# A change to a kernel

A Trainium2 kernel in raw Bass. Each change is traced through the code before it is run; then its result is given, and at the end why.

## The inputs

The reference program's inputs, by name, type and shape:

~~~text
L0_attn_x: float32 [16, 256, 128]
L0_attn_Wq: float32 [128, 128]
L0_attn_Wk: float32 [128, 128]
L0_attn_Wv: float32 [128, 128]
L0_attn_Wbeta: float32 [64, 128]
L0_attn_bbeta: float32 [64]
L0_attn_Wmix: float32 [64, 128]
L0_attn_bmix: float32 [64]
L0_attn_Wout: float32 [128, 128]
L0_attn_bout: float32 [128]
L0_attn_ln_g: float32 [128]
L0_attn_ln_b: float32 [128]
L0_ffn_Wr: float32 [8, 128]
L0_ffn_W1: float32 [8, 128, 512]
L0_ffn_b1: float32 [8, 512]
L0_ffn_W2: float32 [8, 512, 128]
L0_ffn_b2: float32 [8, 128]
L0_ffn_fw1: float32 [128, 512]
L0_ffn_fb1: float32 [512]
L0_ffn_fw2: float32 [512, 128]
L0_ffn_fb2: float32 [128]
L1_attn_decay: float32 [16]
L1_attn_Wq: float32 [128, 128]
L1_attn_Wv: float32 [128, 128]
L1_attn_Wg: float32 [128, 128]
L1_attn_Wo: float32 [128, 128]
L1_attn_ln_gamma: float32 [128]
L1_attn_ln_beta: float32 [128]
L1_ffn_wqkv: float32 [2, 128, 1536]
L1_ffn_q_scale: float32 [2, 64]
L1_ffn_k_scale: float32 [2, 64]
L1_ffn_wo: float32 [2, 512, 128]
L1_ffn_ln_g: float32 [2, 128]
L1_ffn_ln_b: float32 [2, 128]
L1_ffn_w1: float32 [2, 128, 682]
L1_ffn_b1: float32 [2, 682]
L1_ffn_w2: float32 [2, 341, 128]
L1_ffn_b2: float32 [2, 128]
~~~

## The kernel

This version passes the check below. Parts that the changes do not touch are left out, as marked.

~~~python
from collections import namedtuple
from contextlib import ExitStack
import concourse.bass as bass
from concourse import mybir
F32 = mybir.dt.float32
BF16 = mybir.dt.bfloat16
F32R = mybir.dt.float32r
ALU = mybir.AluOpType
ACT = mybir.ActivationFunctionType
AX = mybir.AxisListType
P = 128
NSEQ, SEQ = 16, 256
T = NSEQ * SEQ
CH = 512
NCH = T // CH
SPC = CH // SEQ
# ... lines 17 to 26 left out
DEPTH, HEADS, DH, WIN = 2, 8, 64, 64
INNER = HEADS * DH
NB = INNER // P
# ... lines 30 to 39 left out
def chunk(c):
    return bass.ds(c * CH, CH)
class Kernel:
    def __init__(self, nc, dram, out, ctx):
        self.nc, self.dram, self.out, self.ctx = nc, dram, out, ctx
        self.started, self.turned, self.stored, self.weights_in = (
            ctx.enter_context(nc.semaphore(n)) for n in ("started", "tiles_turned", "tiles_stored", "weights_in"))
# ... lines 47 to 50 left out
        self.ps = [ctx.enter_context(nc.psum_tensor(f"bank{i}", [P, CH], F32)) for i in range(8)]
# ... lines 52 to 67 left out
    k.XT = k.sb("XT", [P, T])
    k.H = k.sb("H", [P, T + CH])
# ... lines 70 to 78 left out
def store(k):
    nc = k.nc
    of = k.out.rearrange("b t d -> (b t) d").rearrange("(n p) d -> p n d", p=P)
    with ExitStack() as ctx:
        tok = k.sb("tok_out", [P, NT, P], ctx=ctx)
        sem = lambda n: ctx.enter_context(nc.semaphore(n))
        total, written = map(sem, ("total", "y_written"))
# ... lines 86 to 88 left out
        def _(dve):
            for q in range(NCH):
                cols = slice(q * CH, (q + 1) * CH)
                nc.vector.tensor_tensor(k.XT[:, cols], k.XT[:, cols], k.H[:, cols], ALU.add).then_inc(total, 1)
        @block.tensor
        def _(pe):
            for n in range(NT):
# ... lines 96 to 98 left out
                t = nc.tensor.transpose(k.ps[(n // 4) % 2][:, (n % 4) * P:(n % 4 + 1) * P],
                                        k.XT[:, n * P:(n + 1) * P], k.const["ident"][:])
# ... lines 101 to 103 left out
        def _(act):
            for q in range(NCH):
                act.wait_ge(turned, q + 1)
                nc.scalar.activation(tok[:, 4 * q:4 * q + 4, :], k.ps[q % 2][:].rearrange("p (a b) -> p a b", a=4),
                                     ACT.Copy).then_inc(copied, 1)
# ... lines 109 to 114 left out
EARLY = 24
ROW = P + 2
Routes = namedtuple("Routes", "lg pr oh1 oh2 oh val eq mx sm rs p1 p2 v over one fb slot elig")
# ... lines 118 to 124 left out
def route_chances(dve, x, n, step):
    step(dve.tensor_reduce(x.sm, x.pr, AX.X, ALU.add))
    step(dve.reciprocal(x.rs, x.sm))
    step(dve.tensor_tensor(x.pr, x.pr, wide_column(x.rs, n), ALU.mult))
def route_top_value(k, dve, x, n, n0, step, top):
    index = k.const["iota8"][:, n0:n0 + n, :]
    step(dve.tensor_reduce(top, x.pr, AX.X, ALU.max))
    step(dve.tensor_tensor(x.eq, x.pr, wide_column(top, n), ALU.is_equal))
    step(dve.tensor_tensor(x.val, x.eq, index, ALU.mult))
# ... lines 134 to 137 left out
def route_top(k, dve, x, n, n0, step, top, hot):
    route_top_value(k, dve, x, n, n0, step, top)
    route_top_place(k, dve, x, n, n0, step, hot)
def eligible(nc, x, e, n, before, elig_r):
    nc.vector.tensor_tensor(x.elig, x.oh[:, :, e], x.fb, ALU.is_gt).then_inc(elig_r, 1)
    nc.vector.wait_ge(elig_r, 2 * e + 1)
    nc.vector.tensor_tensor_scan(before[:, 1:n + 1], x.one, x.elig, 0.0, ALU.mult, ALU.add).then_inc(elig_r, 1)
# ... lines 145 to 148 left out
def share_sum(dve, x, step):
    step(dve.tensor_tensor(x.sm, x.p1, x.p2, ALU.add))
    step(dve.tensor_scalar(x.sm, x.sm, 1e-9, None, ALU.max))
def share_out(k, dve, x, n, n0, step):
    tiles = slice(n0, n0 + n)
    step(dve.reciprocal(x.rs, x.sm))
    dve.tensor_tensor(k.share[:, 0, tiles], x.p1, x.rs, ALU.mult)
    return dve.tensor_tensor(k.share[:, 1, tiles], x.p2, x.rs, ALU.mult)
def late_logits(k, n):
    at = (n - EARLY) * NE
    return k.nc.tensor.matmul(k.ps[7][:, at:at + NE], k.H[:, n * P:(n + 1) * P], k.const["wr"][:], start=True, stop=True)
# ... lines 160 to 163 left out
def route_places(k, dve, x, n, n0, bank, step, placed):
    tiles = slice(n0, n0 + n)
    step(dve.tensor_tensor(x.val, bank[:, 0:NE * n].rearrange("p (e n) -> p n e", n=n), k.const["slotbase"][:, tiles, :], ALU.add))
    for c, hot in enumerate((x.oh1, x.oh2)):
        step(dve.tensor_tensor(x.eq, x.val, hot, ALU.mult))
        step(dve.tensor_reduce(x.slot, x.eq, AX.X, ALU.add))
        dve.scalar_tensor_tensor(k.dst[:, c, tiles], x.fb, float(NE * CAP), x.slot, ALU.mult, ALU.add).then_inc(placed, 1)
        dve.wait_ge(placed, c + 1)
    step(dve.tensor_copy(k.fbb[:, tiles], x.fb))
def linear_attention(k, w):
    nc, ps = k.nc, k.ps
    with ExitStack() as big:
# ... lines 176 to 186 left out
        with ExitStack() as ctx:
# ... lines 188 to 192 left out
            sem = lambda n: ctx.enter_context(nc.semaphore(n))
            const_in = sem("const_in")
            k.first_spent = const_in.num
            ident_in, gate_in = sem("ident_in"), sem("gate_weights_in")
            x_in = [sem(f"x_in{q}") for q in range(NCH)]
            stats_r, mean_r, logged, rstd_r, normed, x_turned, x_kept, h_turned, h_kept = map(sem, (
                "tok_stats_r", "tok_mean_r", "tok_logged", "tok_rstd_r", "tok_normed_r", "x_turned", "x_kept", "h_turned", "h_kept"))
            diff, logits, gates, clipped, emptied, wout_mm = map(sem, (
# ... lines 201 to 225 left out
            def _(pe):
# ... lines 227 to 240 left out
                def gate(c):
# ... lines 242 to 245 left out
                    for m in range(M0):
                        nc.tensor.matmul(ps[bank + m][:], w["wbeta"][:, m, :], k.H[:, chunk(c)], start=True, stop=True)
                    nc.tensor.matmul(ps[bank + 2][:], wmixd[:], k.H[:, chunk(c)], start=True, stop=True).then_inc(logits, 1)
# ... lines 249 to 264 left out
                nc.tensor.matmul(ps[BH][:, 0:1], k.const["centre"][:], w["vec0"][:, 4:5], start=True, stop=True).then_inc(wout_mm, 1)
            @block.scalar
            def _(act):
                nc.scalar.preload_act_table_set(LNEXP)
                act.wait_ge(k.started, 1)
                def keep_input(q):
                    act.wait_ge(x_turned, q + 1)
                    nc.scalar.activation(k.XT[:, chunk(q)], ps[BX][:], ACT.Copy).then_inc(x_kept, 1)
                def root(q):
                    r = rs[:, 4 * q:4 * q + 4]
                    act.wait_ge(mean_r, q + 1)
                    nc.scalar.activation(r, mv[:, 4 * q:4 * q + 4, 1:2].rearrange("p n o -> p (n o)"), ACT.Ln,
                                         bias=k.eps[:, 0:1]).then_inc(logged, 1)
                    act.wait_ge(logged, q + 1)
                    nc.scalar.activation(r, r, ACT.Exp, scale=-0.5).then_inc(rstd_r, 1)
                for q in range(NCH):
                    keep_input(q)
                    root(q)
# ... lines 283 to 285 left out
                for c in range(NCH):
                    bank = gate_bank(c)
                    act.wait_ge(logits, c + 1)
                    for m in range(M0):
                        nc.scalar.activation(beta[m][:, chunk(c)], ps[bank + m][:], ACT.Sigmoid,
                                             bias=w["vec0"][:, m:m + 1]).then_inc(gates, 1)
                    nc.scalar.activation(mix(0, c), ps[bank + 2][:], ACT.Sigmoid, bias=bd[:, 0:1]).then_inc(gates, 1)
                    nc.scalar.activation(mix(1, c), ps[bank + 2][:], ACT.Sigmoid, bias=bd[:, 1:2],
                                         scale=-1.0).then_inc(gates, 1)
                act.wait_ge(k.weights_in, 16 * len(SCAN_WEIGHTS))
            @block.vector
            def _(dve):
                nc.vector.memset(k.H[:, T:T + CH], 0.0)
# ... lines 299 to 309 left out
                def scale(q):
# ... lines 311 to 314 left out
                def keep_normed(q):
                    dve.wait_ge(h_turned, q + 1)
                    nc.vector.tensor_copy(k.H[:, chunk(q)], ps[BH][:]).then_inc(h_kept, 1)
                def clip(c):
                    dve.wait_ge(gates, 4 * c + 2)
                    for m in range(M0):
                        nc.vector.tensor_scalar(beta[m][:, chunk(c)], beta[m][:, chunk(c)], BMIN, BMAX,
# ... lines 322 to 324 left out
                scale(0)
# ... lines 326 to 330 left out
                nc.vector.tensor_tensor(bd[:, 0:1], w["vec0"][:, 2:3], w["vec0"][:, 3:4], ALU.subtract).then_inc(diff, 1)
                nc.vector.tensor_tensor(bd[:, 1:2], w["vec0"][:, 3:4], w["vec0"][:, 2:3], ALU.subtract).then_inc(diff, 1)
                for q in range(1, NCH):
                    scale(q)
# ... lines 335 to 346 left out
        with ExitStack() as ctx:
            buf = lambda n: k.sb(n, [P, CH], ctx=ctx)
            ka, kb, qa, qb, ek, eq, phk, phq = map(buf, ("ka", "kb", "qa", "qb", "ek", "eq", "phk", "phq"))
# ... lines 350 to 354 left out
            spread = rounded("spread_r", [P, D0, P])
            phk_parts = [rounded(f"phk_{part}", [P, CH]) for part in ("hi", "lo")]
            share_parts = [[rounded(f"phq_share_{part}{m}", [P, CH]) for m in range(M0)] for part in ("hi", "lo")]
# ... lines 358 to 363 stand in the diff
            column = lambda i: spent[:, (6 * NE + i) * EARLY:(6 * NE + i + 1) * EARLY]
            late_cols = k.sb("route_cols", [P, 5, EARLY], ctx=ctx)
            oh = k.sb("oh_early", [P, EARLY, NE], ctx=ctx)
# ... lines 367 to 369 left out
            sem = lambda n: ctx.enter_context(nc.semaphore(n))
            (k_mm, q_mm, v_mm, u_mm, den_mm, p_mm, sum_mm, rot, rope_sum, exped, plus1, phi, v_sb, k_scan, u_done, s_scan,
             t_done, kp_done, ln_den, rden, shared, mixed_r, eps_set, spread_r, phk_hi, phk_lo, share_hi, share_lo) = map(sem, (
                 "k_mm", "q_mm", "v_mm", "u_mm", "den_mm", "p_mm", "sum_mm", "rot", "rope_sum", "exped", "plus1", "phi", "v_sb",
                 "k_scan", "u_done", "s_scan", "t_done", "kp_done", "ln_den", "rden", "phq_shared", "phq_mixed", "deps_set",
                 "spread_made", "phk_hi", "phk_lo", "share_hi", "share_lo"))
# ... lines 376 to 381 stand in the diff
            k.scan_spent = counted.num
            BK, BKS, BR, BV, BO = 0, 1, 2, 3, 7
            NS = 2 * D0
# ... lines 385 to 390 left out
                    sp.dma_start(k.ys[q * 8 * P:(q + 1) * 8 * P, :].rearrange("(p t) w -> p t w", p=P),
                                 empty[:, 0:8, 0:P]).then_inc(k.cleared, 16)
                sp.wait_ge(k.cleared, 16 * N_CLEAR)
# ... lines 394 to 405 stand in the diff
                    nc.tensor.matmul(ps[BK][:], w["wq0"][:], k.H[:, chunk(c)], start=True, stop=True)
                    nc.tensor.matmul(ps[BKS][:], w["wq0s"][:], k.H[:, chunk(c)], start=True, stop=True).then_inc(q_mm, 1)
                def values(c):
                    if c > 0:
                        pe.wait_ge(ln_den, 2 * c)
                    nc.tensor.matmul(ps[BR][:], w["wv0"][:], k.H[:, chunk(c)], start=True, stop=True).then_inc(v_mm, 1)
                def keys_spread(c, d):
# ... lines 413 to 415 left out
                    for part in range(2):
                        m = nc.tensor.matmul(ps[BV + d][:], spread[:, d, :], phk_parts[part][:], start=(part == 0), stop=(part == 1))
                    m.then_inc(u_mm, 1)
                def denominator(c, m):
                    if m == 0:
                        if c > 1:
                            pe.wait_ge(logged2, c - 1)
                        else:
                            pe.wait_ge(v_sb, c + 1)
                    else:
                        pe.wait_ge(ln_den, 2 * c + 1)
                    pe.wait_ge(kp_done, 2 * c + m + 1)
                    nc.tensor.matmul(ps[BR][:], w["headsum"][:], K[m][:], start=True, stop=True).then_inc(den_mm, 1)
                def queries_spread(c, i):
# ... lines 430 to 434 left out
                    for part in range(2):
                        m = nc.tensor.matmul(ps[BV + i % 4][:], spread[:, i // 2, :], share_parts[part][i % 2][:],
                                             start=(part == 0), stop=(part == 1))
                    m.then_inc(p_mm, 1)
                def summed(c, i):
                    pe.wait_ge(t_done, NS * c + i + 1)
                    if i == 0 and c > 0:
                        pe.wait_ge(z_done, c)
                    nc.tensor.matmul(ps[BO][:], wout[:], TT[i % 4][:], start=(i == 0), stop=(i == NS - 1)).then_inc(sum_mm, 1)
                def z_variance(c):
                    pe.wait_ge(squared1, c + 1)
# ... lines 446 to 452 stand in the diff
                def x_centre(c):
                    pe.wait_ge(resid, c + 1)
# ... lines 455 to 470 stand in the diff
                                             start=True, stop=True)
                    m.then_inc(lg_mm, 1)
# ... lines 473 to 479 stand in the diff
                                     start=False, stop=True).then_inc(counted, 1)
                def x_variance(c):
                    pe.wait_ge(squared2, c + 1)
                    pe.wait_ge(logged1, c + 1)
                    if c > 0:
                        pe.wait_ge(lg_sb, min(c, EARLY // 4))
                    nc.tensor.matmul(ps[BR][:], k.const["mean"][:], sq2[:], start=True, stop=True).then_inc(var2, 1)
                def turn_rows(q):
                    if q == 0:
                        pe.wait_ge(t_done, NS * NCH)
                        pe.wait_ge(normed2, EARLY // 4)
                    if q >= 4:
                        pe.wait_ge(tok_sb, q - 3)
                    for n in range(4 * q, 4 * q + 4):
                        t = nc.tensor.transpose(ps[BV + q % 4][:, (n % 4) * P:(n % 4 + 1) * P], k.H[:, n * P:(n + 1) * P],
# ... lines 495 to 529 stand in the diff
                        queries_spread(c, 5)
                        queries_spread(c, 6)
# ... lines 532 to 553 stand in the diff
                count_early(0)
                z_variance(c)
# ... lines 556 to 569 left out
                pe.wait_ge(z_done, NCH)
                pe.wait_ge(normed2, NCH - 1)
# ... lines 572 to 574 left out
            def _(act):
                nc.scalar.preload_act_table_set(LNEXP)
                act.wait_ge(eps_set, 1)
                def den_log(c, m):
                    act.wait_ge(den_mm, 2 * c + m + 1)
                    if c > 0:
                        act.wait_ge(shared, 2 * c + m - 1)
                    nc.scalar.activation(lden[m][:], ps[BR][:], ACT.Ln, bias=deps[:, 0:1]).then_inc(ln_den, 1)
                def inverse(c, m):
                    act.wait_ge(ln_den, 2 * c + m + 1)
                    nc.scalar.activation(lden[m][:], lden[m][:], ACT.Exp, scale=-1.0).then_inc(rden, 1)
                def share_high(c, m):
                    act.wait_ge(shared, 2 * c + m + 1)
                    if c > 0:
                        act.wait_ge(p_mm, NS * c + m - 1)
                    nc.scalar.activation(share_parts[0][m][:], mixed[m][:], ACT.Copy).then_inc(share_hi, 1)
                def key_high(c):
                    act.wait_ge(phi, 2 * c + 1)
                    if c > 0:
                        act.wait_ge(u_mm, 4 * c)
                    nc.scalar.activation(phk_parts[0][:], phk[:], ACT.Copy).then_inc(phk_hi, 1)
                def keep_values(c):
# ... lines 597 to 599 left out
                    nc.scalar.activation(vs[c % 2][:], ps[BR][:], ACT.Copy).then_inc(v_sb, 1)
                def exponent(c, which):
                    a, b, e = ((ka, kb, ek), (qa, qb, eq))[which]
                    act.wait_ge(rope_sum, 2 * c + 1 + which)
                    nc.scalar.activation(e[:], a[:], ACT.Exp).then_inc(exped, 1)
                    nc.scalar.activation(b[:], a[:], ACT.Copy, bias=1.0).then_inc(plus1, 1)
                def bias(c):
                    nc.scalar.activation(k.XT[:, chunk(c)], k.XT[:, chunk(c)], ACT.Identity, bias=w["vec0"][:, 6:7]).then_inc(biased, 1)
                def z_square(c):
                    act.wait_ge(z_done, c + 1)
                    nc.scalar.activation(sq1[:], z[:], ACT.Square).then_inc(squared1, 1)
                def keep_logits(c):
                    act.wait_ge(lg_mm, c + 1)
# ... lines 613 to 624 stand in the diff
                    if q == 0:
                        act.wait_ge(mixed_r, 2 * NCH)
                    act.wait_ge(turned, q + 1)
                    nc.scalar.activation(k.tok[:, 4 * q:4 * q + 4, 0:P], ps[BV + q % 4][:].rearrange("p (a b) -> p a b", a=4),
                                         ACT.Copy).then_inc(tok_sb, 1)
# ... lines 630 to 673 stand in the diff
            def _(dve):
                nc.vector.memset(deps[:], DEN_EPS).then_inc(eps_set, 1)
                nc.vector.tensor_copy(spread[:], w["spread"][:]).then_inc(spread_r, 1)
                nc.vector.memset(k.taken[:, :, 0:1], 0.0)
                cos, sin = w["rope0"][:, 0, :], w["rope0"][:, 1, :]
# ... lines 679 to 686 stand in the diff
                    dve.wait_ge(plus1, 2 * c + 1 + which)
                    if c > 0 and which == 0:
                        dve.wait_ge(phk_lo, c)
                    if c > 0 and which == 1:
                        dve.wait_ge(kp_done, 2 * c)
                        dve.wait_ge(mixed_r, 2 * c)
                    nc.vector.scalar_tensor_tensor(out[:], e[:], 1.0, x1[:], ALU.min, ALU.max).then_inc(phi, 1)
                def key_state(c, m):
                    dve.wait_ge(phi, 2 * c + 1)
                    if c > 0:
                        dve.wait_ge(den_mm, 2 * (c - 1) + m + 1)
                    nc.vector.tensor_tensor_scan(K[m][:], beta[m][:, chunk(c)], phk[:], 0.0, ALU.mult, ALU.add).then_inc(k_scan, 1)
                def outer(c, d):
                    dve.wait_ge(u_mm, 4 * c + d + 1)
                    dve.wait_ge(v_sb, c + 1)
                    nc.vector.tensor_tensor(ps[BV + d][:], ps[BV + d][:], vs[c % 2][:], ALU.mult).then_inc(u_done, 1)
                def state(c, i):
                    dve.wait_ge(u_done, 4 * c + i // 2 + 1)
                    nc.vector.tensor_tensor_scan(S[i][:], beta[i % 2][:, chunk(c)], ps[BV + i // 2][:], 0.0,
                                                 ALU.mult, ALU.add).then_inc(s_scan, 1)
                def term(c, i):
                    dve.wait_ge(p_mm, NS * c + i + 1)
                    dve.wait_ge(s_scan, NS * c + i + 1)
                    if NS * c + i >= 4:
                        dve.wait_ge(sum_mm, NS * c + i - 3)
# ... lines 712 to 720 stand in the diff
                    dve.wait_ge(biased, c + 1)
                    nc.vector.tensor_tensor(k.XT[:, chunk(c)], k.XT[:, chunk(c)], zg[:], ALU.add).then_inc(resid, 1)
                steps_done = [0]
                def step(ins):
                    steps_done[0] += 1
                    ins.then_inc(route_step, 1)
# ... lines 727 to 732 stand in the diff
                def expert_end(e):
# ... lines 734 to 795 stand in the diff
                route_top_value(k, nc.vector, x, EARLY, 0, step, x.p2)
                residual(c)
# ... lines 798 to 804 stand in the diff
                expert_end(1)
                expert_start(2)
                z_scale(c)
                x_add(c)
# ... lines 809 to 814 left out
                x_scale(c)
                expert_end(7)
                route_places(k, nc.vector, x, EARLY, 0, ps[BKS], step, placed)
            @block.gpsimd
            def _(pool):
                def key_dot(c, m):
                    pool.wait_ge(k_scan, 2 * c + m + 1)
                    pool.wait_ge(phi, 2 * c + 2)
# ... lines 823 to 832 left out
                    pool.wait_ge(phk_hi, c + 1)
                    nc.gpsimd.tensor_tensor(phk_parts[1][:], phk[:], phk_parts[0][:].bitcast(F32), ALU.subtract).then_inc(phk_lo, 1)
# ... lines 835 to 859 stand in the diff
                                      k.share[:, 0, 0:EARLY]).then_inc(tails, 1)
                nc.gpsimd.tensor_copy(k.tok[:, 0:EARLY, P + 1:P + 2].rearrange("p n o -> p (n o)").bitcast(mybir.dt.uint32),
# ... lines 862 to 882 left out
UNITS = 5
AMONG = (3, 4, 5, 6)
def routing(k, w, wide, slots):
    nc, ps = k.nc, k.ps
    with ExitStack() as ctx:
# ... lines 888 to 895 left out
        before = k.sb("before", [P, LATE + 1], BF16, ctx)
# ... lines 897 to 902 left out
        sem = lambda n: ctx.enter_context(nc.semaphore(n))
        (small_in, logit_mm, shifted, exped, route_step, elig_r, counted, turned, tok_sb, routed, tails, h_hi, h_lo,
         gelu, g_hi, g_lo, unit_mm, mask_mm, z_mm, mask_sb, z_r, added, placed) = map(sem, (
# ... lines 906 to 911 left out
        outer = lambda c: ps[1 + UNITS + c % 2]
        raw_in = [sem(f"raw_in{i}") for i in range(4)]
# ... lines 914 to 937 left out
        def _(pe):
# ... lines 939 to 961 left out
            def sums(c):
# ... lines 963 to 966 left out
                for j in range(NJ):
                    pe.wait_ge(g_lo, NJ * c + j + 1)
                    for a, b in PASSES:
                        o = nc.tensor.matmul(outer(c)[:], wide["w2e"][a][:, NE, j * P:(j + 1) * P],
# ... lines 971 to 976 left out
            for n in range(EARLY, NT):
                q = n // 4
                t = nc.tensor.transpose(row_bank(q)[:, (n % 4) * P:(n % 4 + 1) * P], k.H[:, n * P:(n + 1) * P],
# ... lines 980 to 1025 left out
        def _(act):
            def rounded(i):
                n, e = pieces[i]
                act.wait_ge(raw_in[i % 4], 16 * (i // 4 + 1))
                nc.scalar.activation(wide[n][0][:, e, :], raw[:, i % 4, :], ACT.Copy).then_inc(w_hi, 1)
            def rows(q):
                act.wait_ge(turned, q - EARLY // 4 + 1)
                nc.scalar.activation(tok[:, 4 * q:4 * q + 4, 0:P], row_bank(q)[:].rearrange("p (a b) -> p a b", a=4),
                                     ACT.Copy).then_inc(tok_sb, 1)
            def split_high(c):
                if c > 1:
                    act.wait_ge(unit_mm, NJ * (c - 1))
                nc.scalar.activation(Hp[0][:, c % 2, :], k.H[:, chunk(c)], ACT.Copy).then_inc(h_hi, 1)
# ... lines 1039 to 1050 left out
            for i in range(NCH + 1):
                if i < NCH:
                    for j in range(NJ):
# ... lines 1054 to 1057 left out
                        nc.scalar.activation(G[:, j, :], inner(u)[:], ACT.Gelu, bias=w["b1e"][:, NE, j:j + 1]).then_inc(gelu, 1)
# ... lines 1059 to 1063 left out
                if i > 0:
# ... lines 1065 to 1068 left out
                    nc.scalar.activation(WE, ps[0][:], ACT.Copy).then_inc(mask_sb, 1)
        @block.vector
        def _(dve):
# ... lines 1072 to 1087 left out
            def split_low(c):
                dve.wait_ge(h_hi, c + 1)
                V.tensor_tensor(Hp[1][:, c % 2, :], k.H[:, chunk(c)], Hp[0][:, c % 2, :].bitcast(F32),
# ... lines 1091 to 1100 left out
            route_top(k, V, x, LATE, EARLY, step, x.p1, x.oh1)
            step(V.scalar_tensor_tensor(x.pr, x.oh1, -2.0, x.pr, ALU.mult, ALU.add))
            route_top(k, V, x, LATE, EARLY, step, x.p2, x.oh2)
            step(V.tensor_tensor(x.oh, x.oh1, x.oh2, ALU.add))
# ... lines 1105 to 1113 left out
            for i in range(NCH + 1):
# ... lines 1115 to 1129 left out
                if i > 0:
# ... lines 1131 to 1133 left out
                    V.scalar_tensor_tensor(outer(c)[:], outer(c)[:], w["b2e"][:, NE:NX], WE,
                                           ALU.add, ALU.mult).then_inc(z_r, 1)
                    dve.wait_ge(z_r, c + 1)
                    V.tensor_tensor(k.XT[:, chunk(c)], outer(c)[:], k.XT[:, chunk(c)], ALU.add).then_inc(added, 1)
def expert_layers(k, w, wide, slots, Y, y_in):
    nc, ps = k.nc, k.ps
    with ExitStack() as ctx:
# ... lines 1141 to 1146 left out
        sem = lambda n: ctx.enter_context(nc.semaphore(n))
# ... lines 1148 to 1151 left out
        S = len(STEPS)
# ... lines 1153 to 1216 left out
        def _(act):
# ... lines 1218 to 1223 left out
            def finish(s):
# ... lines 1225 to 1228 left out
                nc.scalar.activation(Yf[:, s % 2, 0:nt * P], ps[4 + s % 2][:, 0:nt * P], ACT.Identity,
                                     bias=w["b2e"][:, e:e + 1]).then_inc(y_sb, 1)
            split_high(0)
            for i in range(S + 1):
                if i + 1 < S:
                    split_high(i + 1)
                if i < S:
                    e, t0, nt = STEPS[i]
                    for j in range(NJ):
# ... lines 1238 to 1240 left out
                        nc.scalar.activation(G[:, j, 0:nt * P], ps[j][:, 0:nt * P], ACT.Gelu,
                                             bias=w["b1e"][:, e, j:j + 1]).then_inc(gelu, 1)
# ... lines 1243 to 1284 left out
def combine(k, Y, y_in):
    nc, ps = k.nc, k.ps
    with ExitStack() as ctx:
        sem = lambda n: ctx.enter_context(nc.semaphore(n))
        summed_pool, summed_dve, turned, resid = map(sem, ("pair_sum_pool", "pair_sum_dve", "pair_turned", "resid_e"))
# ... lines 1290 to 1373 left out
def prepare_split(k, l, raw, pool):
# ... lines 1375 to 1385 left out
    for i in range(2):
        scale = raw["qks"][:, i, :].rearrange("p (o d) -> p o d", o=1).to_broadcast([P, 2 * SPC, DH])
# ... lines 1388 to 1392 left out
def retention(k):
    nc, ps = k.nc, k.ps
    with ExitStack() as ctx:
# ... lines 1396 to 1403 left out
        sem = lambda n: ctx.enter_context(nc.semaphore(n))
        dec_r, v_mm, q_mm, g_mm, h_r, state, y_r, gm_r, gate_act, gate_r, ygm_r, yg_r, o_mm, resid, normed = map(
            sem, ("dec_r", "v1_mm", "q1_mm", "g1_mm", "h1_r", "state1", "y1_r", "gm1_r", "gate_act",
                  "gate1_r", "ygm1_r", "yg1_r", "o1_mm", "resid1", "x1_normed"))
        centred, squared, var = ([sem(f"{n}_r{i}") for i in range(3)] for n in ("centred", "squared", "var"))
        root_r = [sem(f"root_r{i}") for i in range(3)]
        BX, BVAR, BV, BQ, BG, BO = (0, 5, 7), 1, 2, 3, 4, 6
# ... lines 1411 to 1482 left out
        def _(act):
# ... lines 1484 to 1491 left out
            def root(i, c):
                act.wait_ge(root_r[i], 2 * c + 1)
                nc.scalar.activation(rs[i][:], rs[i][:], ACT.Exp, scale=-0.5).then_inc(root_r[i], 1)
# ... lines 1495 to 1536 left out
        def _(dve):
# ... lines 1538 to 1548 left out
            def scale(c):
# ... lines 1550 to 1578 left out
            def residual(c):
                dve.wait_ge(o_mm, c + 1)
                nc.vector.tensor_tensor(k.XT[:, chunk(c)], ps[BO][:], k.XT[:, chunk(c)], ALU.add).then_inc(resid, 1)
            def x_scale(c):
                dve.wait_ge(root_r[2], 2 * c + 2)
                nc.vector.tensor_tensor(k.H[:, chunk(c)], ps[BX[2]][:], rs[2][:], ALU.mult).then_inc(normed, 1)
# ... lines 1585 to 1606 left out
def shift_tokens(k, done, dst, cols):
    first, last = shifted_views(k, cols)
# ... lines 1609 to 1613 left out
RING = 4
# ... lines 1615 to 1617 left out
def local_layer(k, l, shared):
    here = lambda g: chunk(g - l * NCH)
    G0, G1, L = l * NCH, (l + 1) * NCH, l + 1
    nc, ps = k.nc, k.ps
    with ExitStack() as big:
# ... lines 1623 to 1627 left out
        with ExitStack() as ctx:
# ... lines 1629 to 1634 left out
            QK = [k.sb(f"QK{l}_{i}", [P, 2 * NB, CH], ctx=ctx) for i in range(2)]
# ... lines 1636 to 1647 left out
            BX, BS, BT, BO = (0, 1), (2, 3), (4, 5), (6, 7)
# ... lines 1649 to 1670 left out
            def _(pool):
# ... lines 1672 to 1682 left out
                def scale_keys(c, par, t):
# ... lines 1684 to 1687 left out
                    scale = rn[:, par, t, HEADS:2 * HEADS].rearrange("p (h o) -> p h o", o=1)
                    nc.gpsimd.tensor_tensor(x, x, scale.to_broadcast([P, HEADS, DH]), ALU.mult).then_inc(normed, 1)
                def scale_weights(c, p):
                    wait_alone(k, pool, rden_r, NPAIR * c + p + 1)
                    x = W[:, p % RING, :].rearrange("p (a b) -> p a b", a=4)
                    scale = rden[:, p % RING, :].rearrange("p (a o) -> p a o", o=1)
# ... lines 1694 to 1736 left out
            def _(pe):
# ... lines 1738 to 1776 left out
                def scores(c, par, p):
# ... lines 1778 to 1782 left out
                    for blk, tiles in enumerate((slice(0, 2), slice(0, 2), slice(2, 0, -1), slice(2, 4))):
                        for i in range(2):
                            rows = slice(DH * i, DH * (i + 1))
                            o = s * SEQ + blk * WIN
                            keys = QK[par][rows, NB + b, s * SEQ:(s + 1) * SEQ].rearrange("p (a w) -> p a w", w=WIN)[:, tiles, :]
# ... lines 1788 to 1942 left out
            def _(dve):
                nc.vector.memset(sums[:, :, :, 1:2], CLIP2)
                nc.vector.memset(lnb[:], 0.5 * LN_SHIFT * 0.6931471805599453).then_inc(made, 1)
                def rotate(g, t):
                    n, i = NTILE * g + t, t % 2
                    for qk in range(2):
                        dve.wait_ge(squared, 2 * n + qk + 1)
                        need(dve, turned, 2 * n - 2 - qk)
                        x = ps[BX[(t + qk) % 2]][:].rearrange("p (o h d) -> p o h d", o=1, d=DH).to_broadcast([P, 2, HEADS, DH])
                        y = tab[:, qk, 2 * (t % SPC):2 * (t % SPC) + 2, :].rearrange("p c (o d) -> p c o d", o=1)
                        nc.vector.tensor_tensor(R[:, i, qk, :, :].rearrange("p c (h d) -> p c h d", d=DH), x,
                                                y.to_broadcast([P, 2, HEADS, DH]), ALU.mult).then_inc(rotated, 1)
# ... lines 1955 to 2021 left out
        with ExitStack() as ctx:
# ... lines 2023 to 2034 left out
            BX, BV, BO = (0, 1), 2, 3
# ... lines 2036 to 2131 left out
            def _(act):
# ... lines 2133 to 2143 left out
                def gelus(pair, i, j):
# ... lines 2145 to 2149 left out
                    nc.scalar.activation(U[0:rows, i, j, :], g_bank(n)[0:rows, :], ACT.Gelu,
                                         bias=w["vec2"][0:rows, V_B1G + j:V_B1G + j + 1]).then_inc(gelu, 1)
# ... lines 2152 to 2178 left out
            def _(dve):
# ... lines 2180 to 2203 left out
                def residual(pair, i):
                    c = first(pair) + i
                    dve.wait_ge(x_mm, c + 1)
                    nc.vector.scalar_tensor_tensor(k.H[:, here(c)], ps[BO][:], w["vec2"][:, V_B2:V_B2 + 1],
                                                   k.H[:, here(c)], ALU.add, ALU.add).then_inc(resid, 1)
# ... lines 2209 to 2247 left out
def constants():
# ... lines 2249 to 2262 left out
    cos, sin = np.cos(fr).astype(f)[:, d % half].T, np.sin(fr).astype(f)[:, d % half].T
    sin = sin * np.where(d < half, -1, 1).astype(f)[:, None]
    c["rope0"] = np.stack([np.tile(cos, SPC), np.tile(sin, SPC)], 1)
    spread = np.zeros((P, D0, P), f)
# ... lines 2267 to 2281 left out
    scale = np.power(base[None, :], ((t - SEQ // 2) / f(WIN // 2))[:, None])
# ... lines 2283 to 2288 left out
def layouts(a):
# ... lines 2290 to 2305 left out
    add = lambda x, y: np.concatenate([x, y[None]], 0)
# ... lines 2307 to 2336 left out
~~~

## The check

Each version is built for the chip and then run in the instruction-level simulator with its race detector on. The run must end, and the outputs must be finite and agree with the reference within bounds. A version can fail by a data race, a semaphore race, a deadlock, NaN or inf, wrong values, a read of memory that it has not written, or a refusal by the build. The simulator fills memory that was never written with NaN and refuses most reads of bytes that still belong to an earlier tile. The race detector takes semaphore waits and drains, with what follows from them, as order. Queue order serves between TensorE's matmuls and transposes, except in the row-tile case below; on another engine it does not order a compute instruction's write after an earlier compute instruction's read, whatever the distance. It also counts as data races, when nothing orders them, two engines on one PSUM bank and 32-partition quadrant, reads included; two matmuls from different row tiles of one tiling mode into one bank and quadrant; and two Pool instructions in which different Q7 cores both read or both write the same 16 partitions, the cores being counted from each operand's start partition. A wait on an engine's compute instruction covers its earlier compute instructions. Most reads of SBUF or PSUM bytes last written under another tensor's name are refused, padding included.

## Change 1, to the kernel above

~~~diff
--- before.py
+++ after.py
@@ -358,6 +358,7 @@
             lden = [buf(f"lden{m}") for m in range(M0)]
             TT = [buf(f"T{i}") for i in range(4)]
             z, zg, sq1, sq2, rs1, rs2 = map(buf, ("z0", "zg0", "z0_sq", "x0_sq", "z0_rs", "x0_rs"))
+            centred = w["spread"][:].rearrange("p a b -> p (a b)")
             deps = k.sb("deps", [P, 1], ctx=ctx)
             spent = empty[:].rearrange("p a b -> p (a b)")
             wide_view = lambda i: spent[:, i * EARLY * NE:(i + 1) * EARLY * NE].rearrange("p (n e) -> p n e", e=NE)
@@ -376,6 +377,7 @@
             (z_done, squared1, var1, logged1, rstd1, scaled, biased, resid, centred2, squared2, var2, logged2, rstd2,
              normed2) = map(sem, ("z_done", "z_squared", "z_var", "z_logged", "z_rstd", "z_scaled", "x_biased", "resid0",
                                   "x_centred", "x_squared", "x_var", "x_logged", "x_rstd", "x_normed"))
+            z_gained, q_swapped, q_sin, centred_sb = map(sem, ("z_gained", "q_swapped_sb", "q_sin", "x_centred_sb"))
             lg_mm, lg_sb, route_step, shifted, share_set, tails, placed, turned, tok_sb, elig_r, counted = map(sem, (
                 "early_logits", "logits_sb", "early_step", "early_shifted", "early_shares", "early_tails", "early_placed",
                 "early_turned", "early_rows_sb", "early_elig", "early_counted"))
@@ -394,12 +396,14 @@
             @block.tensor
             def _(pe):
                 def keys(c):
-                    if c > 0:
+                    if c > 2:
+                        pe.wait_ge(centred_sb, c - 2)
+                    elif c > 0:
                         pe.wait_ge(rot, 2 * c)
-                    if c > 2:
-                        pe.wait_ge(normed2, c - 2)
                     nc.tensor.matmul(ps[BK][:], w["wk0"][:], k.H[:, chunk(c)], start=True, stop=True)
                 def keys_swapped(c):
+                    if c > 0:
+                        pe.wait_ge(q_swapped, c)
                     nc.tensor.matmul(ps[BKS][:], w["wk0s"][:], k.H[:, chunk(c)], start=True, stop=True).then_inc(k_mm, 1)
                 def queries(c):
                     pe.wait_ge(rot, 2 * c + 1)
@@ -446,7 +450,7 @@
                     if c + 2 < NCH:
                         pe.wait_ge(v_sb, c + 3)
                     elif c + 1 < NCH:
-                        pe.wait_ge(lg_sb, EARLY // 4)
+                        pe.wait_ge(ln_den, 2 * NCH)
                     else:
                         pe.wait_ge(logged2, c)
                     nc.tensor.matmul(ps[BR][:], k.const["mean"][:], sq1[:], start=True, stop=True).then_inc(var1, 1)
@@ -455,16 +459,13 @@
                     if c + 2 < NCH:
                         pe.wait_ge(rot, 2 * (c + 2) + 2)
                     else:
-                        pe.wait_ge(normed2, c)
+                        pe.wait_ge(centred_sb, c)
                     nc.tensor.matmul(ps[BK][:], k.const["centre"][:], k.XT[:, chunk(c)], start=True, stop=True).then_inc(centred2, 1)
                 def router(c):
                     if c == 0:
                         pe.wait_ge(k.late_in, 16 * N_LATE)
                     pe.wait_ge(normed2, c + 1)
-                    if c + 1 < EARLY // 4:
-                        pe.wait_ge(logged1, c + 2)
-                    else:
-                        pe.wait_ge(ln_den, 2 * NCH)
+                    pe.wait_ge(logged1, c + 2)
                     for t in range(4):
                         n = 4 * c + t
                         m = nc.tensor.matmul(ps[BR][:, t * NE:(t + 1) * NE], k.H[:, n * P:(n + 1) * P], k.const["wr"][:],
@@ -473,7 +474,7 @@
                 def count_early(e):
                     cols = slice(e * EARLY, (e + 1) * EARLY)
                     if e == 0:
-                        pe.wait_ge(rot, 2 * NCH)
+                        pe.wait_ge(q_swapped, NCH)
                     pe.wait_ge(elig_r, 2 * e + 2)
                     nc.tensor.matmul(ps[BKS][:, cols], k.const["tri"][:], elig[:], start=True, stop=False)
                     nc.tensor.matmul(ps[BKS][:, cols], k.const["ones"][:], k.taken[:, e, 0:EARLY],
@@ -495,35 +496,29 @@
                                                 k.const["ident"][:])
                     t.then_inc(turned, 1)
                 pe.wait_ge(spread_r, 1)
-                for c in range(-1, NCH):
-                    last, now, more = 0 < c, 0 <= c, c + 1 < NCH
-                    if now:
-                        denominator(c, 1)
-                    if last:
-                        summed(c - 1, 6)
-                    if more:
-                        keys(c + 1)
-                    if last:
-                        summed(c - 1, 7)
+                for c in range(-2, NCH):
+                    last, now, more = 0 < c, 0 <= c, 0 <= c + 1 < NCH
                     if more:
                         keys_swapped(c + 1)
+                    if last:
+                        summed(c - 1, 5)
+                        summed(c - 1, 6)
+                        summed(c - 1, 7)
                     if now:
                         keys_spread(c, 3)
                     if more:
                         values(c + 1)
                         queries(c + 1)
-                    if c == EARLY // 4 + 1:
-                        router(c - 2)
                     if last:
                         z_variance(c - 1)
                     if now:
                         queries_spread(c, 0)
                         queries_spread(c, 1)
-                        summed(c, 0)
                         queries_spread(c, 2)
-                    if 1 < c and c - 1 < EARLY // 4:
+                    if 1 < c and c - 2 < EARLY // 4:
                         router(c - 2)
                     if now:
+                        summed(c, 0)
                         summed(c, 1)
                         queries_spread(c, 3)
                         queries_spread(c, 4)
@@ -532,22 +527,26 @@
                     if last:
                         x_centre(c - 1)
                     if now:
+                        summed(c, 2)
                         queries_spread(c, 7)
-                        summed(c, 2)
                     if last:
                         x_variance(c - 1)
                     if more:
                         keys_spread(c + 1, 0)
                     if now:
                         summed(c, 3)
+                    if more:
+                        denominator(c + 1, 0)
+                    if now:
                         summed(c, 4)
                     if more:
                         keys_spread(c + 1, 1)
-                        denominator(c + 1, 0)
+                        denominator(c + 1, 1)
                         keys_spread(c + 1, 2)
-                    if now:
-                        summed(c, 5)
+                    if c + 2 < NCH:
+                        keys(c + 2)
                 c = NCH - 1
+                summed(c, 5)
                 summed(c, 6)
                 summed(c, 7)
                 turn_rows(0)
@@ -613,12 +612,28 @@
                     if c == 0:
                         act.wait_ge(k.cleared, 16 * N_CLEAR)
                     nc.scalar.activation(spent[:, 4 * c * NE:4 * (c + 1) * NE], ps[BR][:, 0:4 * NE], ACT.Copy).then_inc(lg_sb, 1)
+                def gain(c):
+                    act.wait_ge(z_done, c + 1)
+                    if c > 0:
+                        act.wait_ge(resid, c)
+                    nc.scalar.activation(zg[:], z[:], ACT.Copy, scale=w["vec0"][:, 5:6]).then_inc(z_gained, 1)
+                def keep_swapped(c):
+                    act.wait_ge(q_mm, c + 1)
+                    if c > 0:
+                        act.wait_ge(phi, 2 * c)
+                    nc.scalar.activation(qb[:], ps[BKS][:], ACT.Copy).then_inc(q_swapped, 1)
+                def keep_centred(c):
+                    act.wait_ge(centred2, c + 1)
+                    if c > 0:
+                        act.wait_ge(normed2, c)
+                    nc.scalar.activation(centred, ps[BK][:], ACT.Copy).then_inc(centred_sb, 1)
                 def x_square(c):
                     act.wait_ge(centred2, c + 1)
                     nc.scalar.activation(sq2[:], ps[BK][:], ACT.Square).then_inc(squared2, 1)
-                def root(c, var, logged, rstd, r):
+                def root_log(c, var, logged, r):
                     act.wait_ge(var, c + 1)
                     nc.scalar.activation(r[:], ps[BR][:], ACT.Ln, bias=k.eps[:, 0:1]).then_inc(logged, 1)
+                def root_exp(c, logged, rstd, r):
                     act.wait_ge(logged, c + 1)
                     nc.scalar.activation(r[:], r[:], ACT.Exp, scale=-0.5).then_inc(rstd, 1)
                 def keep_rows(q):
@@ -630,44 +645,54 @@
                 for c in range(-1, NCH):
                     last, now, more = 0 < c, 0 <= c, c + 1 < NCH
                     if now:
-                        inverse(c, 0)
-                        bias(c)
-                        den_log(c, 1)
                         inverse(c, 1)
                         share_high(c, 0)
+                        share_high(c, 1)
+                    if last:
+                        z_square(c - 1)
                     if more:
                         keep_values(c + 1)
+                    if last:
+                        gain(c - 1)
+                    if more:
+                        keep_swapped(c + 1)
+                    if last:
+                        root_log(c - 1, var1, logged1, rs1)
+                        root_exp(c - 1, logged1, rstd1, rs1)
+                    if more:
+                        exponent(c + 1, 0)
+                    if 1 < c and c - 2 < EARLY // 4:
+                        keep_logits(c - 2)
                     if now:
-                        share_high(c, 1)
-                    if c == EARLY // 4 + 1:
-                        keep_logits(c - 2)
-                    if last:
-                        z_square(c - 1)
-                        root(c - 1, var1, logged1, rstd1, rs1)
+                        bias(c)
                     if c == EARLY // 4 + 1:
                         act.wait_ge(shifted, 1)
                         nc.scalar.activation(x.pr, x.pr, ACT.Exp).then_inc(exped, 1)
-                    if more:
-                        exponent(c + 1, 0)
-                    if 1 < c and c - 1 < EARLY // 4:
-                        keep_logits(c - 2)
                     if more:
                         key_high(c + 1)
                         exponent(c + 1, 1)
                     if last:
                         x_square(c - 1)
-                        root(c - 1, var2, logged2, rstd2, rs2)
+                        keep_centred(c - 1)
+                        root_log(c - 1, var2, logged2, rs2)
                     if more:
                         den_log(c + 1, 0)
+                    if last:
+                        root_exp(c - 1, logged2, rstd2, rs2)
+                    if more:
+                        inverse(c + 1, 0)
+                        den_log(c + 1, 1)
                 c = NCH - 1
                 z_square(c)
                 keep_rows(0)
-                root(c, var1, logged1, rstd1, rs1)
+                root_log(c, var1, logged1, rs1)
+                root_exp(c, logged1, rstd1, rs1)
                 keep_rows(1)
                 keep_rows(2)
                 x_square(c)
                 keep_rows(3)
-                root(c, var2, logged2, rstd2, rs2)
+                root_log(c, var2, logged2, rs2)
+                root_exp(c, logged2, rstd2, rs2)
                 keep_rows(4)
                 keep_rows(5)
             @block.vector
@@ -679,8 +704,9 @@
                 def rotate(c, which):
                     mm, a, b = ((k_mm, ka, kb), (q_mm, qa, qb))[which]
                     dve.wait_ge(mm, c + 1)
-                    nc.vector.tensor_tensor(a[:], ps[BK][:], cos, ALU.mult)
-                    nc.vector.tensor_tensor(b[:], ps[BKS][:], sin, ALU.mult).then_inc(rot, 1)
+                    if which == 0:
+                        nc.vector.tensor_tensor(b[:], ps[BKS][:], sin, ALU.mult)
+                    nc.vector.tensor_tensor(a[:], ps[BK][:], cos, ALU.mult).then_inc(rot, 1)
                 def features(c, which):
                     e, x1, out = ((ek, kb, phk), (eq, qb, phq))[which]
                     dve.wait_ge(exped, 2 * c + 1 + which)
@@ -712,9 +738,12 @@
                     nc.vector.tensor_tensor(TT[i % 4][:], ps[BV + i % 4][:], S[i][:], ALU.mult).then_inc(t_done, 1)
                 def residual(c):
                     dve.wait_ge(sum_mm, NS * (c + 1))
+                    if c > 0:
+                        dve.wait_ge(z_gained, c)
                     nc.vector.scalar_tensor_tensor(z[:], ps[BO][:], bout[:, 0:1], k.H[:, chunk(c)], ALU.add, ALU.add).then_inc(z_done, 1)
                 def z_scale(c):
                     dve.wait_ge(rstd1, c + 1)
+                    dve.wait_ge(resid, c)
                     nc.vector.scalar_tensor_tensor(zg[:], z[:], w["vec0"][:, 5:6], rs1[:], ALU.mult, ALU.mult).then_inc(scaled, 1)
                 def x_add(c):
                     dve.wait_ge(scaled, c + 1)
@@ -727,6 +756,7 @@
                     dve.wait_ge(route_step, steps_done[0])
                 def x_scale(c):
                     dve.wait_ge(rstd2, c + 1)
+                    dve.wait_ge(normed2, c)
                     nc.vector.tensor_tensor(k.H[:, chunk(c)], ps[BK][:], rs2[:], ALU.mult).then_inc(normed2, 1)
                 def expert_start(e):
                     eligible(nc, x, e, EARLY, k.taken[:, e, :], elig_r)
@@ -734,62 +764,57 @@
                     over(nc, x, e, EARLY, ps[BKS], step, counted)
                 for c in range(-1, NCH):
                     last, now, more = 0 < c, 0 <= c, c + 1 < NCH
+                    if now:
+                        outer(c, 0)
                     if last:
                         term(c - 1, 7)
-                    if 1 < c:
-                        x_scale(c - 2)
                     if now:
+                        state(c, 0)
                         state(c, 1)
                         outer(c, 1)
                         state(c, 2)
+                        state(c, 3)
                         outer(c, 2)
-                        state(c, 3)
-                    if last:
-                        residual(c - 1)
                     if more:
                         rotate(c + 1, 0)
                     if now:
+                        state(c, 4)
+                    if last:
+                        residual(c - 1)
+                    if now:
+                        state(c, 5)
                         outer(c, 3)
-                        state(c, 4)
-                        state(c, 5)
+                        state(c, 6)
+                    if more:
+                        rotate(c + 1, 1)
+                    if now:
+                        term(c, 0)
+                        term(c, 1)
+                        state(c, 7)
+                        term(c, 2)
                     if c == EARLY // 4 + 1:
                         dve.wait_ge(lg_sb, EARLY // 4)
                         route_shift(nc.vector, x, EARLY, step, shifted)
                     if more:
-                        rotate(c + 1, 1)
-                    if now:
-                        term(c, 0)
-                        state(c, 6)
-                        term(c, 1)
-                        state(c, 7)
-                        term(c, 2)
-                    if last:
-                        z_scale(c - 1)
-                    if more:
                         features(c + 1, 0)
-                    if last:
-                        x_add(c - 1)
+                        key_state(c + 1, 0)
                     if now:
                         term(c, 3)
                         term(c, 4)
                     if more:
-                        key_state(c + 1, 0)
                         features(c + 1, 1)
                         key_state(c + 1, 1)
-                    if now:
-                        term(c, 5)
                     if c == EARLY // 4 + 1:
                         dve.wait_ge(exped, 2 * NCH + 1)
                         route_chances(nc.vector, x, EARLY, step)
                         dve.wait_ge(k.late_in, 16 * N_LATE)
-                    if more:
-                        outer(c + 1, 0)
+                    if now:
+                        term(c, 5)
+                    if c == EARLY // 4 + 1:
+                        route_top_value(k, nc.vector, x, EARLY, 0, step, x.p1)
                     if now:
                         term(c, 6)
-                    if more:
-                        state(c + 1, 0)
                 c = NCH - 1
-                route_top_value(k, nc.vector, x, EARLY, 0, step, x.p1)
                 term(c, 7)
                 route_top_place(k, nc.vector, x, EARLY, 0, step, x.oh1)
                 step(nc.vector.scalar_tensor_tensor(x.pr, x.oh1, -2.0, x.pr, ALU.mult, ALU.add))
@@ -798,7 +823,6 @@
                 route_top_place(k, nc.vector, x, EARLY, 0, step, x.oh2)
                 step(nc.vector.tensor_tensor(x.oh, x.oh1, x.oh2, ALU.add))
                 expert_start(0)
-                x_scale(c - 1)
                 expert_end(0)
                 expert_start(1)
                 share_sum(nc.vector, x, step)
@@ -835,25 +859,50 @@
                 def rope(c, which):
                     a, b = ((ka, kb), (qa, qb))[which]
                     pool.wait_ge(rot, 2 * c + 1 + which)
+                    if which == 1:
+                        pool.wait_ge(q_sin, c + 1)
                     nc.gpsimd.tensor_tensor(a[:], a[:], b[:], ALU.add).then_inc(rope_sum, 1)
                 def weigh(c, m):
                     pool.wait_ge(phi, 2 * c + 2)
                     nc.gpsimd.tensor_tensor(mixed[m][:], phq[:], mix(m, c), ALU.mult).then_inc(mixed_r, 1)
+                def swapped_sine(c):
+                    pool.wait_ge(q_swapped, c + 1)
+                    nc.gpsimd.tensor_tensor(qb[:], qb[:], w["rope0"][:, 1, :], ALU.mult).then_inc(q_sin, 1)
+                def z_scale(c):
+                    pool.wait_ge(z_gained, c + 1)
+                    pool.wait_ge(rstd1, c + 1)
+                    nc.gpsimd.tensor_tensor(zg[:], zg[:], rs1[:], ALU.mult).then_inc(scaled, 1)
+                def x_add(c):
+                    pool.wait_ge(scaled, c + 1)
+                    pool.wait_ge(biased, c + 1)
+                    nc.gpsimd.tensor_tensor(k.XT[:, chunk(c)], k.XT[:, chunk(c)], zg[:], ALU.add).then_inc(resid, 1)
+                def x_scale(c):
+                    pool.wait_ge(centred_sb, c + 1)
+                    pool.wait_ge(rstd2, c + 1)
+                    nc.gpsimd.tensor_tensor(k.H[:, chunk(c)], centred, rs2[:], ALU.mult).then_inc(normed2, 1)
                 for c in range(-1, NCH):
-                    now, more = 0 <= c, c + 1 < NCH
+                    last, now, more = 0 < c, 0 <= c, c + 1 < NCH
                     if now:
                         divide(c, 0)
                         divide(c, 1)
                         share_low(c, 0)
                         share_low(c, 1)
+                    if 1 < c:
+                        x_scale(c - 2)
                     if more:
                         rope(c + 1, 0)
+                        swapped_sine(c + 1)
                         rope(c + 1, 1)
+                    if last:
+                        z_scale(c - 1)
+                        x_add(c - 1)
+                    if more:
                         key_low(c + 1)
                         key_dot(c + 1, 0)
                         key_dot(c + 1, 1)
                         weigh(c + 1, 0)
                         weigh(c + 1, 1)
+                x_scale(NCH - 2)
                 pool.wait_ge(share_set, 1)
                 pool.wait_ge(mixed_r, 2 * NCH)
                 nc.gpsimd.tensor_copy(k.tok[:, 0:EARLY, P:P + 1].rearrange("p n o -> p (n o)"),
~~~

### Trace

1. Hunks in order.
- `centred`: a view of `w["spread"]`.
- Four new semaphores: z_gained, q_swapped, q_sin, centred_sb.
- `keys`, `keys_swapped`, `z_variance`, `x_centre`, `router`, `count_early`: waits exchanged (banks BK, BKS, BR).
- The PE loop is reordered and now starts at c = -2.
- ACT gains `gain`, `keep_swapped` and `keep_centred`; `root` is split in two.
- DVE `rotate` drops the sine of the queries; `residual`, `z_scale` and `x_scale` gain waits; the DVE order changes, and `x_scale(c - 1)` leaves the tail.
- Pool gains `swapped_sine`, `z_scale`, `x_add`, `x_scale`, with `x_scale(NCH - 2)` after its loop.
- Constants: NCH = 8, EARLY//4 = 6, NS = 8.

2. Bank BK. c=-2 issues only keys(0). c=-1 ends with keys(1), which waits rot>=2, the read by rotate(0,1). keys(3), at the end of c=1, waits centred_sb>=1, and keep_centred(0) stands behind x_square(0) on ACT. x_centre(0) had waited rot>=6, which is rotate(2,1). x_centre(6) waits centred_sb>=6 and x_centre(7) waits 7. The bank is handed over properly on each of these trips.

3. Bank BKS. rotate(c,0) reads BKS first and BK second, and the second increments rot. queries(c) waits rot>=2c+1, so both reads are done. ACT reads the swapped queries, then keys_swapped(c+1) waits q_swapped>=c+1. count_early(0) waits q_swapped>=8. ACT on BKS and DVE on BK are different banks. Closed by `pe.wait_ge(q_swapped, c)`.

4. qb. Could keep_swapped(c) overwrite a value still wanted? It waits phi>=2c, so features(c-1,1) has read qb, and that instruction had waited plus1. The Pool sine waits q_swapped and the rope waits q_sin. kb is rewritten on DVE by rotate(C+1,0). The earlier outer(C,0) waits u_mm; the spread product needs the high part of phk, whose producer waits phi for features(C,0). Lines 413 to 415 are left out, but the printed product reads phk_parts. All four Pool operands here are in SBUF, so they are legal.

5. Bank BR. At trip C the order is values(C+1), z_variance(C-1), router(C-2), x_variance(C-1), and the two denominators of C+1.
- values(4) waits ln_den>=8.
- z_variance(2) waits v_sb>=5.
- router(1) waits logged1>=3.
- x_variance(2) waits lg_sb>=2.
- denominator(4,0) waits logged2>=3.
- At C=7, z_variance(6) waits ln_den>=16, the log of denominator(7,1).
Each wait names the read just before it.

6. Deadlock, middle trip C=3. PE summed(2,7) needs term(2,7), which DVE issues second. residual(2) needs sum_mm 24 and z_gained 2; gain(1) is in ACT trip 2. PE z_variance(2) needs squared1 3 and v_sb 5, both early in ACT trip 3. queries_spread(3,0) then lets term(3,0) go. router(1) needs normed2 2, from Pool x_scale(1) ahead of the ropes. x_centre(2) needs resid 3, from Pool x_add(2) after rope(4,1). features(4,0) needs exponent(4,0), which depends on no later PE work. At C=7 keep_logits(5) precedes the wait on shifted. No cycle appears in the printed lines.

7. z, zg, rs1. residual(c) waits z_gained>=c, which also covers z_square(c-1). gain(c) waits resid>=c, so Pool has finished with zg and with rs1 before root_log(c) writes rs1. In the tail there is no gain(7). ACT had waited centred2>=7 in x_square(6), and x_centre(6) waited resid>=7, which follows z_scale(6). rs1 is therefore ordered there too. The scaled and resid counts have two producers, but DVE waits resid>=7 before its own eighth increment.

8. rs2 in the loop. Its writer is root_log(c, var2, ..., rs2) on ACT; its reader is Pool's `nc.gpsimd.tensor_tensor(k.H[:, chunk(c)], centred, rs2[:], ALU.mult)`. Inside the loop keep_centred(c) waits normed2>=c and stands before root_log(c). For c=1..6 this orders the write after x_scale(c-1).

9. rs2 in the tail. keep_centred(7) is not called. ACT issues z_square(7), rows, `root_log(c, var1, logged1, rs1)`, rows, x_square(7), rows, and `root_log(c, var2, logged2, rs2)`. Does anything order Pool's x_scale(6), which reads rs2, before this write? It increments normed2 to 7.
- root_log waits var2>=8. x_variance(7) waits squared2 8, logged1 8, lg_sb 6.
- x_square(7) waits centred2 8. x_centre(7) now waits resid 8 and centred_sb 7; the old wait was `pe.wait_ge(normed2, c)` with c=7, exactly the missing one. centred_sb 7 comes before x_scale(6), not after it.
- resid 8 comes from DVE: z_scale(7) waits rstd1 8 and resid 7, and x_add(7) waits scaled 8 and biased 8. Pool's part in these is x_add(6), issued before x_scale(6).
- z_variance(7) waits logged2 7, an ACT increment that x_scale(6) itself depends on.
- turn_rows waits normed2>=6 only, and keep_rows waits mixed_r 16, from Pool trip c=6.
- DVE's `dve.wait_ge(normed2, c)` follows rstd2>=8, after the write.

10. One further wait exists: PE's `pe.wait_ge(normed2, NCH - 1)`. Lines 556 to 569 are left out, so the place of x_variance(7) is not seen. That block has fourteen lines. Five turn_rows, seven count_early, x_centre(7) and x_variance(7) would fill it exactly, before this wait. The two or three lines after the wait fit the late logits, which use H chunk 6 and BO. On that reading the wait comes too late for rs2. Formerly x_scale(6) stood on DVE ahead of x_add(7), so resid 8 carried the order; moving it to Pool removed that.

11. Other new accesses. `centred` is [P, 512], matching ps[BK]; the DVE copy out of w["spread"] precedes it through spread_r and the chain to centred2. k.H chunk 6 is written by Pool after residual(6), through z_done, resid and centred2. x_scale(7) on DVE waits normed2>=7. These close.

12. Weighing. Values and progress look sound: in time x_scale(6) runs far ahead of the last root_log. The detector counts between Pool and ACT only order from waits and drains, however, and none is visible between Pool's read of rs2 in x_scale(6) and ACT's last write of rs2. The forecast is a data race on rs2; the remaining doubt is the unseen place of x_variance(7) and other left-out waits.

Verdict before the run: it fails with a data race (chance of passing: 14 in 100).

### Result

The version failed with a data race.

~~~text
RaceCondition: Single-core race (core 0)
WRITE(x0_rs) without proper synchronization with prior op READ(x0_rs) which is Pool instruction #124, but this WRITE is only synchronized with Pool instructions through #123.
Prior Instruction I-2860 :  PL TensorTensor wait:S[x_rstd]>=7 out=[dt.float32@H_set+3072:[[4608, 128], [1, 512]]] in=[dt.float32@spread_set:[[512, 128], [1, 512]], dt.float32@x0_rs_set:[[512, 128], [1, 512]]] op=AluOpType.mult  update:S[x_normed]++1
Current Instruction I-1763 : ACT Activation wait:S[x_var]>=8 out=[dt.float32@x0_rs_set:[[512, 128], [1, 512]]] in=[dt.float32@bank2_set:[[512, 128], [1, 512]], dt.float32@eps_set:[[1, 128], [1, 1]], 1, 0] func=ActivationFunctionType.Ln  update:S[x_logged]++1
~~~

## Trying a fix

Step 9 found this fault: x0_rs is rs2; Pool instruction #124, with x_rstd>=7, is x_scale(6), and the ACT Ln with x_var>=8 is the last root_log. Pool is covered only through #123. ACT must wait for normed2 7 directly before that write.

~~~diff
--- before.py
+++ after.py
@@ -692,4 +692,5 @@
                 x_square(c)
                 keep_rows(3)
+                act.wait_ge(normed2, NCH - 1)
                 root_log(c, var2, logged2, rs2)
                 root_exp(c, logged2, rstd2, rs2)
~~~

The seventh normed2 increment is x_scale(6) itself, so its read of rs2 now precedes the Ln. The eighth, on DVE, needs rstd2 8 and so follows the wait. No cycle is visible: x_scale(6) needs centred_sb 7 and rstd2 7, both from the last ACT loop trip, and no tail work. The tail uses of rs1, z and zg are ordered through resid 7 and z_gained 7. A second hidden race in left-out lines remains the risk. Chance of passing: 88 in 100.

The patched version passed the check.

The run confirms that `act.wait_ge(normed2, NCH - 1)` before the last Ln cures the fault: Pool's read of `rs2` now precedes ACT's rewrite by a wait. The version was not run on a chip. That Ln and what ACT issues after it now wait for `x_scale(6)`, which stays on Pool. Making `x_centre(7)` wait for `normed2` 7 again would give the same order through `centred2` 8 and `x_square(7)`, so the wait need not stand directly before the Ln; no run tested that.

## Why change 1 failed

By the check's text, a write must be ordered by waits or drains after another engine's earlier read. Before the change `x_scale(6)` stood on DVE ahead of `x_add(7)`, and `x_centre(7)` waited for `normed2` 7; the change moved the read to Pool and put `centred_sb` 7, which comes before it, in place of that wait. The Trainium skill's architecture overview says that engines synchronize only through semaphores, so a chip has no protection either: a late Pool could scale chunk 6 by logarithms or by chunk 7's roots. Such harm was not run.

The trace in hindsight. Step 9 decided it and holds: it named the pair on `rs2` and the lost `pe.wait_ge(normed2, c)` at c=7. Its "x_add(6), issued before x_scale(6)" likely also accounts for the #123 bound. Step 8's range c=1..6 recounts correctly.

Step 10 rested on left-out lines and a guess at what fills the fourteen of them. The failed run settles its doubt: no wait there ordered the read before this write. Step 12's "in time x_scale(6) runs far ahead" is a guess that no run shows. The patched version passed with one wait added, so no further fault that the check sees is left in it.

To carry over. When a reader of a reused buffer moves to another engine, or a wait that carried its order is exchanged for one on an earlier event, recheck the next write of that buffer. Do so in the tail as well, where a loop helper that carried the order may not be called.
